# A change to a kernel

A Trainium2 kernel in raw Bass. Each change is traced through the code before it is run; then its result is given, and at the end why.

## The inputs

From the reference program:

~~~python
kernel_name = 'mk_adj_preln_d1_adj_r2_6c73da'
_drawn_inputs = setup_inputs
def setup_inputs(seed: int=0):
    np.random.seed(seed)
    _w = jnp.asarray
    def _rec_inputs():
        import jax
        import jax.numpy as jnp
        _gk = jax.random.key(seed)
        x = -0.0005207 + 1.001 * jax.random.normal(jax.random.fold_in(_gk, 1), (16, 512, 128), jnp.float32)
        _a = jax.random.bernoulli(jax.random.fold_in(_gk, 2), 0.03125, (16, 512, 512))
        _a = jnp.logical_or(_a, jnp.swapaxes(_a, -1, -2))
        _a = jnp.logical_or(_a, jnp.eye(512, dtype=bool))
        _af = _a.astype(jnp.float32)
        _af = _af * jax.random.uniform(jax.random.fold_in(_gk, 3), (16, 512, 512), jnp.float32, 0.05, 1)
        adj = _af
        return (x, adj)
    x, adj = _rec_inputs()
    def _L0_gnn_setup():
        import jax, jax.numpy as jnp
        import numpy as np
        B, N, F = (8, 512, 128)
        OUT, REL = (128, 16)
        NADJ = 7
        key = jax.random.key(seed)
        k0, k1, k2, k3, k4 = jax.random.split(key, 5)
        features = jax.random.normal(k0, (B, N, F), dtype=jnp.float32)
        A1 = jax.random.uniform(k1, (B, N, N), dtype=jnp.float32)
        A2 = jax.random.uniform(k2, (B, N, N), dtype=jnp.float32)
        W = jax.random.normal(k3, (NADJ, F + REL, OUT), dtype=jnp.float32) * 0.05
        W_edges = jnp.ones((NADJ, REL), dtype=jnp.float32)
        b = jax.random.uniform(k4, (N, OUT), dtype=jnp.float32, minval=-0.05, maxval=0.05)
        return {'features': features, 'A1': A1, 'A2': A2, 'W': W, 'W_edges': W_edges, 'b': b}
    _L0_gnn_all = _L0_gnn_setup()
    _L0_gnn_in = {k: v for k, v in _L0_gnn_all.items() if k in ('W', 'W_edges', 'b')}
    del _L0_gnn_all
    return {'x': x, 'adj': adj, 'L0_gnn_W': _L0_gnn_in['W'], 'L0_gnn_W_edges': _L0_gnn_in['W_edges'], 'L0_gnn_b': _L0_gnn_in['b']}
def setup_inputs(seed=0):
    import zlib
    import numpy as np
    out = dict(_drawn_inputs(seed))
    spreads = {'L0_gnn_W_edges': (1.0, 0.2)}
    factors = {'L0_gnn_b': 8.0}
    for name, (base, spread) in spreads.items():
        noise = np.random.default_rng([zlib.crc32(name.encode()), seed]).standard_normal(out[name].shape)
        drawn = base * np.exp(spread * noise) if base else spread * noise
        out[name] = jnp.asarray(drawn.astype(out[name].dtype))
    for name, factor in factors.items():
        out[name] = (out[name] * factor).astype(out[name].dtype)
    return out
~~~

## The kernel

This version passes the check below.

~~~python
from contextlib import ExitStack
import concourse.bass as bass
from concourse import mybir
def gnn_layer(nc, x, adj, W, W_edges, bias, out):
    fp32 = mybir.dt.float32
    fp32r = mybir.dt.float32r
    ALU = mybir.AluOpType
    ACT = mybir.ActivationFunctionType
    B, N, F = x.shape
    R, FE, O = W.shape
    REL = FE - F
    P = 128
    C = N // P
    EPS = 1e-5
    FWD, BWD, EYE = (0, 1), (3, 4), (2, 5, 6)
    ORDER = (*EYE, *BWD, *FWD)
    BANK = {r: s % 3 for s, r in enumerate(ORDER)}
    BEFORE = {}
    for s, r in enumerate(ORDER):
        earlier = [q for q in ORDER[:s] if BANK[q] == BANK[r]]
        BEFORE[r] = (earlier[-1], 0) if earlier else ([q for q in ORDER if BANK[q] == BANK[r]][-1], 1)
    K4 = 4
    KB = 2 * K4
    RANK1 = (*FWD, *BWD)
    ctx = ExitStack()
    with ctx:
        def sb(name, shape, dt=fp32):
            return ctx.enter_context(nc.sbuf_tensor(name, shape, dt))
        def bank(name):
            return ctx.enter_context(nc.psum_tensor(name, [P, N], fp32))
        def sem(name):
            return ctx.enter_context(nc.semaphore(name))
        def pair(make, name, *args):
            return [make(f"{name}{q}", *args) for q in range(2)]
        ident = sb("ident", [P, P])
        minus_half, eps, minus_one = (sb(s, [P, C]) for s in ("minus_half", "eps", "minus_one"))
        ones = sb("ones", [P, C, 2])
        w_sb = sb("w_sb", [P, R, O])
        w_hi = sb("w_hi", [P, R, O], fp32r)
        w_lo = sb("w_lo", [P, R, O], fp32r)
        we_sb = sb("we_sb", [REL, R, O])
        wedge = sb("wedge", [REL, R])
        c_col = sb("c_col", [P, R])
        c_parts = sb("c_parts", [P, len(RANK1), KB])
        c_rows = sb("c_rows", [KB, len(RANK1), O], fp32r)
        bias_sb = sb("bias_sb", [P, C, O])
        a_sb = pair(sb, "a_sb", [P, C, N])
        a_hi = pair(sb, "a_hi", [P, C, N], fp32r)
        a_lo = pair(sb, "a_lo", [P, C, N], fp32r)
        at_hi = pair(sb, "at_hi", [P, C, N], fp32r)
        at_lo = pair(sb, "at_lo", [P, C, N], fp32r)
        x_sb = pair(sb, "x_sb", [P, C, F])
        xb_sb = pair(sb, "xb_sb", [P, C, F])
        h_sb = pair(sb, "h_sb", [P, C, F])
        h_hi = pair(sb, "h_hi", [P, C, F], fp32r)
        h_lo = pair(sb, "h_lo", [P, C, F], fp32r)
        ht_hi = pair(sb, "ht_hi", [P, N], fp32r)
        ht_lo = pair(sb, "ht_lo", [P, N], fp32r)
        stats = pair(sb, "stats", [P, C, 6])
        mean_var = pair(sb, "mean_var", [P, C, 2])
        var_eps = pair(sb, "var_eps", [P, C])
        neg_mean = pair(sb, "neg_mean", [P, C])
        rstd = pair(sb, "rstd", [P, C])
        shift = pair(sb, "shift", [P, C])
        sums = pair(sb, "sums", [P, 2, C])
        sum_parts = pair(sb, "sum_parts", [P, C, 2, K4])
        fwd_hi = sb("fwd_hi", [P, N], fp32r)
        fwd_lo = sb("fwd_lo", [P, N], fp32r)
        bwd_hi = sb("bwd_hi", [P, N], fp32r)
        bwd_lo = sb("bwd_lo", [P, N], fp32r)
        sum_rows = sb("sum_rows", [KB, N], fp32r)
        best = sb("best", [P, N])
        o_sb = pair(sb, "o_sb", [P, C, O])
        at_ps = pair(bank, "at_ps")
        misc_ps = bank("misc_ps")
        fwd_ps = bank("fwd_ps")
        bwd_ps = bank("bwd_ps")
        rel_ps = [bank(f"rel_ps{q}") for q in range(3)]
        w_loaded, we_loaded, wedge_loaded, bias_loaded = (
            sem(s) for s in ("w_loaded", "we_loaded", "wedge_loaded", "bias_loaded"))
        a_loaded = [[sem(f"a_loaded{q}_{j}") for j in range(C)] for q in range(2)]
        x_loaded = pair(sem, "x_loaded")
        out_stored = pair(sem, "out_stored")
        ident_zeroed, ident_ready, consts_ready = sem("ident_zeroed"), sem("ident_ready"), sem("consts_ready")
        c_multiplied, c_ready, c_zeroed, c_hi_ready, c_split = (
            sem(s) for s in ("c_multiplied", "c_ready", "c_zeroed", "c_hi_ready", "c_split"))
        c_turned, c_rows_ready = sem("c_turned"), sem("c_rows_ready")
        w_hi_ready, w_lo_ready = sem("w_hi_ready"), sem("w_lo_ready")
        bn_done, mean_var_ready, ve_ready, rstd_ready, shift_ready = (
            sem(s) for s in ("bn_done", "mean_var_ready", "ve_ready", "rstd_ready", "shift_ready"))
        h_ready, h_hi_ready, h_lo_ready = sem("h_ready"), sem("h_hi_ready"), sem("h_lo_ready")
        h_turned, ht_hi_ready, ht_lo_ready = sem("h_turned"), sem("ht_hi_ready"), sem("ht_lo_ready")
        a_hi_ready = [sem(f"a_hi_ready{j}") for j in range(C)]
        a_lo_ready = [sem(f"a_lo_ready{j}") for j in range(C)]
        a_turned = [sem(f"a_turned{i}") for i in range(C)]
        at_hi_ready = [sem(f"at_hi_ready{i}") for i in range(C)]
        at_lo_ready = [sem(f"at_lo_ready{i}") for i in range(C)]
        sum_hi_ready, sums_split = sem("sum_hi_ready"), sem("sums_split")
        sums_turned, sum_rows_ready = sem("sums_turned"), sem("sum_rows_ready")
        xb_ready = sem("xb_ready")
        fwd_done, fwd_hi_ready, fwd_lo_ready = sem("fwd_done"), sem("fwd_hi_ready"), sem("fwd_lo_ready")
        bwd_done, bwd_hi_ready, bwd_lo_ready = sem("bwd_done"), sem("bwd_hi_ready"), sem("bwd_lo_ready")
        rel_done = [sem(f"rel_done{r}") for r in range(R)]
        joined = [sem(f"joined{r}") for r in range(R)]
        best_turned, out_ready = sem("best_turned"), sem("out_ready")
        def wait(eng, semaphore, count):
            if not isinstance(count, int) or count > 0:
                eng.wait_ge(semaphore, count)
        def after(k, q):
            return (k, 1) if q == 0 else (k + 1, 0)
        def before(k, q):
            return (k, 0) if q == 1 else (k - 1, 1)
        PAIRS = B // 2
        def all_batches(eng, step):
            step(0, 0, True, 2)
            step(0, 1, False, 2)
            with eng.Fori(1, PAIRS - 1) as k:
                step(k, 0, False, 2)
                step(k, 1, False, 2)
            step(PAIRS - 1, 0, False, 1)
            step(PAIRS - 1, 1, False, 0)
        block = ctx.enter_context(nc.Block())
        @block.sync
        def _(sp):
            def load_x(k, q):
                sp.dma_start(x_sb[q][:], x[2 * k + q, :, :].rearrange("(j p) f -> p j f", p=P)).then_inc(x_loaded[q], 16)
            def load_a(k, q, j):
                sp.dma_start(a_sb[q][:, j, :], adj[2 * k + q, j * P:(j + 1) * P, :]).then_inc(a_loaded[q][j], 16)
            def reload(k, q):
                b = 2 * k + q
                sp.wait_ge(h_ready, b + 1)
                sp.wait_ge(xb_ready, b + 1)
                load_x(k + 1, q)
                sp.wait_ge(a_turned[C - 1], b + 1)
                for j in range(C):
                    sp.wait_ge(a_lo_ready[j], b + 1)
                    load_a(k + 1, q, j)
            def store(k, q):
                sp.wait_ge(out_ready, 2 * k + q + 1)
                sp.dma_start(out[2 * k + q, :, :].rearrange("(j p) o -> p j o", p=P), o_sb[q][:]).then_inc(out_stored[q], 16)
            load_x(0, 0)
            for j in range(C):
                load_a(0, 0, j)
            sp.dma_start(we_sb[:], W[:, F:FE, :].rearrange("r d o -> d r o")).then_inc(we_loaded, 16)
            with nc.allow_non_contiguous_dma(reason="a few hundred bytes, once"):
                sp.dma_start(wedge[:], W_edges.rearrange("r d -> d r")).then_inc(wedge_loaded, 16)
            sp.dma_start(w_sb[:], W[:, 0:F, :].rearrange("r f o -> f r o")).then_inc(w_loaded, 16)
            sp.dma_start(bias_sb[:], bias.rearrange("(j p) o -> p j o", p=P)).then_inc(bias_loaded, 16)
            load_x(0, 1)
            for j in range(C):
                load_a(0, 1, j)
            reload(0, 0)
            reload(0, 1)
            with sp.Fori(0, PAIRS - 2) as k:
                store(k, 0)
                reload(k + 1, 0)
                store(k, 1)
                reload(k + 1, 1)
            for k in (PAIRS - 2, PAIRS - 1):
                store(k, 0)
                store(k, 1)
            sp.wait_ge(out_stored[0], 16 * PAIRS)
            sp.wait_ge(out_stored[1], 16 * PAIRS)
        @block.gpsimd
        def _(pool):
            def reciprocal_std(k, q):
                b = 2 * k + q
                pool.wait_ge(mean_var_ready, b + 1)
                wait(pool, h_ready, b - 1)
                pool.tensor_tensor(var_eps[q][:], mean_var[q][:, :, 1], eps[:], ALU.add)
                pool.tensor_tensor(neg_mean[q][:], mean_var[q][:, :, 0], minus_one[:], ALU.mult).then_inc(ve_ready, 1)
                pool.wait_ge(ve_ready, b + 1)
                pool.tensor_tensor(rstd[q][:], var_eps[q][:], minus_half[:], ALU.pow).then_inc(rstd_ready, 1)
                pool.wait_ge(rstd_ready, b + 1)
                pool.tensor_tensor(shift[q][:], neg_mean[q][:], rstd[q][:], ALU.mult).then_inc(shift_ready, 1)
            def split_a(k, q, j):
                b = 2 * k + q
                pool.wait_ge(a_hi_ready[j], b + 1)
                wait(pool, bwd_done, b - 1)
                pool.tensor_tensor(a_lo[q][:, j, :], a_sb[q][:, j, :], a_hi[q][:, j, :].bitcast(fp32),
                                   ALU.subtract).then_inc(a_lo_ready[j], 1)
            def split_h(k, q):
                b = 2 * k + q
                pool.wait_ge(h_hi_ready, b + 1)
                wait(pool, fwd_done, b - 1)
                pool.tensor_tensor(h_lo[q][:], h_sb[q][:], h_hi[q][:].bitcast(fp32),
                                   ALU.subtract).then_inc(h_lo_ready, 1)
            def add_bias(k, q):
                b = 2 * k + q
                pool.wait_ge(x_loaded[q], 16 * (k + 1))
                wait(pool, out_ready, b - 1)
                pool.tensor_tensor(xb_sb[q][:], x_sb[q][:], bias_sb[:], ALU.add).then_inc(xb_ready, 1)
            def split_sums(k, q):
                b = 2 * k + q
                wait(pool, sums_turned, b - 1)
                pool.wait_ge(a_hi_ready[C - 1], b + 1)
                pool.wait_ge(at_hi_ready[C - 1], b + 1)
                for t in range(2):
                    both = sums[q][:, t, :].unsqueeze(2).to_broadcast([P, C, 2])
                    last = pool.tensor_tensor(sum_parts[q][:, :, t, 0:K4:2].bitcast(fp32r), both, ones[:], ALU.mult)
                last.then_inc(sum_hi_ready, 1)
                pool.wait_ge(sum_hi_ready, b + 1)
                for t in range(2):
                    both = sums[q][:, t, :].unsqueeze(2).to_broadcast([P, C, 2])
                    last = pool.tensor_tensor(sum_parts[q][:, :, t, 1:K4:2], both, sum_parts[q][:, :, t, 0:K4:2],
                                              ALU.subtract)
                last.then_inc(sums_split, 1)
            def step(k, q, first, left):
                split_sums(k, q)
                if left:
                    ahead = after(k, q)
                    reciprocal_std(*ahead)
                    split_a(*ahead, 0)
                    split_a(*ahead, 1)
                    split_h(*ahead)
                    split_a(*ahead, 2)
                    split_a(*ahead, 3)
                    add_bias(*ahead)
            pool.memset(ident[:], 0.0).then_inc(ident_zeroed, 1)
            pool.memset(minus_half[:], -0.5)
            pool.memset(eps[:], EPS)
            pool.memset(minus_one[:], -1.0)
            pool.memset(ones[:], 1.0).then_inc(consts_ready, 1)
            pool.wait_ge(ident_zeroed, 1)
            pool.affine_select(out=ident[:], in_=ident[:], compare_op=ALU.not_equal, fill=1.0, base=0,
                               pattern=[[-1, P]], channel_multiplier=1).then_inc(ident_ready, 1)
            pool.wait_ge(consts_ready, 1)
            reciprocal_std(0, 0)
            for j in range(C):
                split_a(0, 0, j)
            split_h(0, 0)
            pool.wait_ge(bias_loaded, 16)
            add_bias(0, 0)
            all_batches(pool, step)
        @block.scalar
        def _(act):
            def round_a(k, q, j):
                b = 2 * k + q
                act.wait_ge(a_loaded[q][j], 16 * (k + 1))
                wait(act, bwd_done, b - 1)
                wait(act, sums_split, b - 1)
                act.activation(a_hi[q][:, j, :], a_sb[q][:, j, :], ACT.Copy,
                               accum_out=sums[q][:, 0, j:j + 1]).then_inc(a_hi_ready[j], 1)
            def round_at(k, q, i):
                b = 2 * k + q
                act.wait_ge(a_turned[i], b + 1)
                wait(act, fwd_done, b - 1)
                act.activation(at_hi[q][:, i, :], at_ps[i % 2][:], ACT.Copy,
                               accum_out=sums[q][:, 1, i:i + 1]).then_inc(at_hi_ready[i], 1)
            def normalise(k, q):
                b = 2 * k + q
                act.wait_ge(x_loaded[q], 16 * (k + 1))
                act.wait_ge(shift_ready, b + 1)
                wait(act, h_lo_ready, b - 1)
                wait(act, h_turned, b - 1)
                for j in range(C):
                    last = act.activation(h_sb[q][:, j, :], x_sb[q][:, j, :], ACT.Relu,
                                          bias=shift[q][:, j:j + 1], scale=rstd[q][:, j:j + 1])
                last.then_inc(h_ready, 1)
            def round_ht(k, q):
                b = 2 * k + q
                act.wait_ge(h_turned, b + 1)
                wait(act, rel_done[EYE[-1]], b - 1)
                act.activation(ht_hi[q][:], misc_ps[:], ACT.Copy).then_inc(ht_hi_ready, 1)
            def round_fwd(b):
                act.wait_ge(fwd_done, b + 1)
                wait(act, rel_done[FWD[-1]], b)
                act.activation(fwd_hi[:], fwd_ps[:], ACT.Copy).then_inc(fwd_hi_ready, 1)
            def round_bwd(b):
                act.wait_ge(bwd_done, b + 1)
                wait(act, rel_done[BWD[-1]], b)
                act.activation(bwd_hi[:], bwd_ps[:], ACT.Copy).then_inc(bwd_hi_ready, 1)
            def rows_of_sums(b):
                act.wait_ge(sums_turned, b + 1)
                wait(act, rel_done[FWD[-1]], b)
                act.activation(sum_rows[:], misc_ps[0:KB, :], ACT.Copy).then_inc(sum_rows_ready, 1)
            def join_first(b):
                r = ORDER[0]
                act.wait_ge(rel_done[r], b + 1)
                wait(act, best_turned, b)
                act.activation(best[:], rel_ps[BANK[r]][:], ACT.Identity,
                               bias=c_col[:, r:r + 1]).then_inc(joined[r], 1)
            def step(k, q, first, left):
                b = 2 * k + q
                if left:
                    ahead = after(k, q)
                    round_a(*ahead, 0)
                    round_a(*ahead, 1)
                    normalise(*ahead)
                    round_at(*ahead, 0)
                round_bwd(b)
                if left:
                    round_a(*ahead, 2)
                    round_a(*ahead, 3)
                    round_at(*ahead, 1)
                rows_of_sums(b)
                round_fwd(b)
                join_first(b)
                if left:
                    round_at(*ahead, 2)
                    round_at(*ahead, 3)
                    round_ht(*ahead)
            for j in range(C):
                round_a(0, 0, j)
            normalise(0, 0)
            for i in range(C):
                round_at(0, 0, i)
            round_ht(0, 0)
            act.wait_ge(w_loaded, 16)
            act.activation(w_hi[:], w_sb[:], ACT.Copy).then_inc(w_hi_ready, 1)
            act.wait_ge(c_turned, 1)
            act.activation(c_rows[:].rearrange("k r o -> k (r o)"), rel_ps[0][0:KB, :],
                           ACT.Copy).then_inc(c_rows_ready, 1)
            act.wait_ge(c_ready, 1)
            all_batches(act, step)
        @block.vector
        def _(dve):
            def moments(k, q):
                b = 2 * k + q
                dve.wait_ge(x_loaded[q], 16 * (k + 1))
                for j in range(C):
                    last = dve.bn_stats(stats[q][:, j, :], x_sb[q][:, j, :])
                last.then_inc(bn_done, 1)
            def mean_and_variance(k, q):
                for j in range(C):
                    last = dve.bn_aggr(mean_var[q][:, j, :], stats[q][:, j, :])
                last.then_inc(mean_var_ready, 1)
            def round_h(k, q):
                b = 2 * k + q
                dve.wait_ge(h_ready, b + 1)
                wait(dve, fwd_done, b - 1)
                dve.tensor_copy(h_hi[q][:], h_sb[q][:]).then_inc(h_hi_ready, 1)
            def split_at(k, q, i):
                b = 2 * k + q
                dve.wait_ge(at_hi_ready[i], b + 1)
                wait(dve, fwd_done, b - 1)
                dve.tensor_tensor(at_lo[q][:, i, :], at_ps[i % 2][:], at_hi[q][:, i, :].bitcast(fp32),
                                  ALU.subtract).then_inc(at_lo_ready[i], 1)
            def split_ht(k, q):
                b = 2 * k + q
                dve.wait_ge(ht_hi_ready, b + 1)
                wait(dve, rel_done[EYE[-1]], b - 1)
                dve.tensor_tensor(ht_lo[q][:], misc_ps[:], ht_hi[q][:].bitcast(fp32),
                                  ALU.subtract).then_inc(ht_lo_ready, 1)
            def split_fwd(b):
                dve.wait_ge(fwd_hi_ready, b + 1)
                dve.tensor_tensor(fwd_lo[:], fwd_ps[:], fwd_hi[:].bitcast(fp32),
                                  ALU.subtract).then_inc(fwd_lo_ready, 1)
            def split_bwd(b):
                dve.wait_ge(bwd_hi_ready, b + 1)
                dve.tensor_tensor(bwd_lo[:], bwd_ps[:], bwd_hi[:].bitcast(fp32),
                                  ALU.subtract).then_inc(bwd_lo_ready, 1)
            def join(b, s):
                r = ORDER[s]
                dve.wait_ge(rel_done[r], b + 1)
                dve.wait_ge(joined[ORDER[s - 1]], b + 1)
                if r in EYE:
                    dve.scalar_tensor_tensor(out=best[:], in0=rel_ps[BANK[r]][:], scalar=c_col[:, r:r + 1],
                                             in1=best[:], op0=ALU.add, op1=ALU.max).then_inc(joined[r], 1)
                else:
                    dve.tensor_tensor(best[:], rel_ps[BANK[r]][:], best[:], ALU.max).then_inc(joined[r], 1)
            def finish(k, q):
                b = 2 * k + q
                dve.wait_ge(best_turned, b + 1)
                dve.wait_ge(xb_ready, b + 1)
                wait(dve, out_stored[q], 16 * k)
                dve.tensor_tensor(o_sb[q][:].rearrange("p j o -> p (j o)"), misc_ps[:],
                                  xb_sb[q][:].rearrange("p j o -> p (j o)"), ALU.add).then_inc(out_ready, 1)
            def step(k, q, first, left):
                b = 2 * k + q
                if left:
                    ahead = after(k, q)
                    split_at(*ahead, 0)
                if not first:
                    finish(*before(k, q))
                split_bwd(b)
                if left:
                    split_at(*ahead, 1)
                    round_h(*ahead)
                split_fwd(b)
                if left:
                    split_at(*ahead, 2)
                join(b, 1)
                join(b, 2)
                if left:
                    split_at(*ahead, 3)
                join(b, 3)
                join(b, 4)
                if left:
                    split_ht(*ahead)
                join(b, 5)
                if left > 1:
                    moments(k + 1, q)
                    dve.wait_ge(bn_done, b + 3)
                join(b, 6)
                if left > 1:
                    mean_and_variance(k + 1, q)
            dve.memset(c_parts[:], 0.0).then_inc(c_zeroed, 1)
            moments(0, 0)
            dve.wait_ge(bn_done, 1)
            mean_and_variance(0, 0)
            round_h(0, 0)
            moments(0, 1)
            dve.wait_ge(bn_done, 2)
            mean_and_variance(0, 1)
            dve.wait_ge(c_multiplied, 1)
            dve.tensor_copy(c_col[:], rel_ps[0][:, 0:R]).then_inc(c_ready, 1)
            dve.wait_ge(c_ready, 1)
            dve.wait_ge(c_zeroed, 1)
            for s, (r0, r1) in enumerate((FWD, BWD)):
                last = dve.tensor_copy(c_parts[:, 2 * s:2 * s + 2, K4 * s:K4 * s + 2].bitcast(fp32r),
                                       c_col[:, r0:r1 + 1].unsqueeze(2).to_broadcast([P, 2, 2]))
            last.then_inc(c_hi_ready, 1)
            dve.wait_ge(c_hi_ready, 1)
            for s, (r0, r1) in enumerate((FWD, BWD)):
                last = dve.tensor_tensor(c_parts[:, 2 * s:2 * s + 2, K4 * s + 2:K4 * s + 4],
                                         c_col[:, r0:r1 + 1].unsqueeze(2).to_broadcast([P, 2, 2]),
                                         c_parts[:, 2 * s:2 * s + 2, K4 * s:K4 * s + 2], ALU.subtract)
            last.then_inc(c_split, 1)
            for i in range(C):
                split_at(0, 0, i)
            split_ht(0, 0)
            dve.wait_ge(w_hi_ready, 1)
            dve.tensor_tensor(w_lo[:], w_sb[:], w_hi[:].bitcast(fp32), ALU.subtract).then_inc(w_lo_ready, 1)
            all_batches(dve, step)
            finish(PAIRS - 1, 1)
        @block.tensor
        def _(pe):
            def turn_a(k, q, i):
                b = 2 * k + q
                if i == 0:
                    for j in range(C):
                        pe.wait_ge(a_loaded[q][j], 16 * (k + 1))
                wait(pe, at_lo_ready[(i - 2) % C], b + 1 if i >= 2 else b)
                for j in range(C):
                    last = pe.transpose(at_ps[i % 2][:, j * P:(j + 1) * P], a_sb[q][:, j, i * P:(i + 1) * P], ident[:])
                last.then_inc(a_turned[i], 1)
            def turn_h(k, q):
                b = 2 * k + q
                pe.wait_ge(h_ready, b + 1)
                wait(pe, sum_rows_ready, b)
                for j in range(C):
                    last = pe.transpose(misc_ps[:, j * P:(j + 1) * P], h_sb[q][:, j, :], ident[:])
                last.then_inc(h_turned, 1)
            def turn_sums(k, q):
                b = 2 * k + q
                pe.wait_ge(sums_split, b + 1)
                wait(pe, out_ready, b)
                for j in range(C):
                    last = pe.transpose(misc_ps[0:KB, j * P:(j + 1) * P],
                                        sum_parts[q][:, j, :, :].rearrange("p t k -> p (t k)"), ident[:])
                last.then_inc(sums_turned, 1)
            def turn_best(k, q, last_batch=False):
                b = 2 * k + q
                pe.wait_ge(joined[ORDER[-1]], b + 1)
                if last_batch:
                    pe.wait_ge(sum_rows_ready, b + 1)
                else:
                    pe.wait_ge(ht_lo_ready, b + 2)
                for j in range(C):
                    last = pe.transpose(misc_ps[:, j * P:(j + 1) * P], best[:, j * P:(j + 1) * P], ident[:])
                last.then_inc(best_turned, 1)
            def passes(out, w_hi_, w_lo_, m_hi, m_lo, start, stop):
                pe.matmul(out, w_hi_, m_hi, start=start, stop=False)
                pe.matmul(out, w_hi_, m_lo, start=False, stop=False)
                return pe.matmul(out, w_lo_, m_hi, start=False, stop=stop)
            def bwd(k, q, j):
                b = 2 * k + q
                if j == 0:
                    pe.wait_ge(h_hi_ready, b + 1)
                    pe.wait_ge(h_lo_ready, b + 1)
                    wait(pe, bwd_lo_ready, b)
                pe.wait_ge(a_hi_ready[j], b + 1)
                pe.wait_ge(a_lo_ready[j], b + 1)
                last = passes(bwd_ps[:], h_hi[q][:, j, :], h_lo[q][:, j, :], a_hi[q][:, j, :], a_lo[q][:, j, :],
                              j == 0, j == C - 1)
                if j == C - 1:
                    last.then_inc(bwd_done, 1)
            def fwd(k, q, i):
                b = 2 * k + q
                if i == 0:
                    wait(pe, fwd_lo_ready, b)
                pe.wait_ge(at_hi_ready[i], b + 1)
                pe.wait_ge(at_lo_ready[i], b + 1)
                last = passes(fwd_ps[:], h_hi[q][:, i, :], h_lo[q][:, i, :], at_hi[q][:, i, :], at_lo[q][:, i, :],
                              i == 0, i == C - 1)
                if i == C - 1:
                    last.then_inc(fwd_done, 1)
            def relation(k, q, r):
                b = 2 * k + q
                prior, back = BEFORE[r]
                wait(pe, joined[prior], b + 1 - back)
                if r == EYE[0]:
                    pe.wait_ge(ht_hi_ready, b + 1)
                    pe.wait_ge(ht_lo_ready, b + 1)
                elif r == BWD[0]:
                    pe.wait_ge(bwd_hi_ready, b + 1)
                    pe.wait_ge(bwd_lo_ready, b + 1)
                    pe.wait_ge(sum_rows_ready, b + 1)
                elif r == FWD[0]:
                    pe.wait_ge(fwd_hi_ready, b + 1)
                    pe.wait_ge(fwd_lo_ready, b + 1)
                m_hi, m_lo = ((ht_hi[q], ht_lo[q]) if r in EYE else (bwd_hi, bwd_lo) if r in BWD else (fwd_hi, fwd_lo))
                to = rel_ps[BANK[r]][:]
                last = passes(to, w_hi[:, r, :], w_lo[:, r, :], m_hi[:], m_lo[:], True, r in EYE)
                if r not in EYE:
                    last = pe.matmul(to, c_rows[:, RANK1.index(r), :], sum_rows[:], start=False, stop=True)
                last.then_inc(rel_done[r], 1)
            def step(k, q, first, left):
                ahead = after(k, q)
                bwd(k, q, 0)
                bwd(k, q, 1)
                if left:
                    turn_a(*ahead, 0)
                bwd(k, q, 2)
                if not first:
                    turn_best(*before(k, q))
                bwd(k, q, 3)
                fwd(k, q, 0)
                if left:
                    turn_a(*ahead, 1)
                fwd(k, q, 1)
                fwd(k, q, 2)
                turn_sums(k, q)
                fwd(k, q, 3)
                relation(k, q, EYE[0])
                if left:
                    turn_a(*ahead, 2)
                relation(k, q, EYE[1])
                relation(k, q, EYE[2])
                if left:
                    turn_a(*ahead, 3)
                relation(k, q, BWD[0])
                relation(k, q, BWD[1])
                if left:
                    turn_h(*ahead)
                relation(k, q, FWD[0])
                relation(k, q, FWD[1])
            pe.wait_ge(we_loaded, 16)
            pe.wait_ge(wedge_loaded, 16)
            for r in range(R):
                last = pe.matmul(rel_ps[0][:, r:r + 1], we_sb[:, r, :], wedge[:, r:r + 1], start=True, stop=True)
            last.then_inc(c_multiplied, 1)
            pe.wait_ge(ident_ready, 1)
            for i in range(C):
                turn_a(0, 0, i)
            turn_h(0, 0)
            pe.wait_ge(c_split, 1)
            for s in range(len(RANK1)):
                last = pe.transpose(rel_ps[0][0:KB, s * O:(s + 1) * O], c_parts[:, s, :], ident[:])
            last.then_inc(c_turned, 1)
            pe.wait_ge(c_rows_ready, 1)
            pe.wait_ge(w_hi_ready, 1)
            pe.wait_ge(w_lo_ready, 1)
            all_batches(pe, step)
            turn_best(PAIRS - 1, 1, last_batch=True)
_INS = ["x", "adj", "L0_gnn_W", "L0_gnn_W_edges", "L0_gnn_b"]
def kernel(**inputs):
    import numpy as np
    import concourse.bacc as bacc
    from concourse import mybir
    from concourse.bass_utils import run_bass_kernel_spmd
    nc = bacc.Bacc("TRN2", target_bir_lowering=False, num_devices=1)
    arrays, args = {}, []
    for name in _INS:
        a = np.ascontiguousarray(inputs[name])
        arrays[f"in_{name}"] = a
        args.append(nc.dram_tensor(f"in_{name}", a.shape, mybir.dt.from_np(a.dtype), kind="ExternalInput").ap())
    out = nc.dram_tensor("out", inputs["x"].shape, mybir.dt.float32, kind="ExternalOutput").ap()
    gnn_layer(nc, *args, out)
    r = run_bass_kernel_spmd(nc, [arrays], core_ids=[0])
    return r.results[0]["out"]
~~~

## The check

Each version is built for the chip and then run in the instruction-level simulator with its race detector on. The run must end, and the outputs must be finite and agree with the reference within bounds. A version can fail by a data race, a semaphore race, a deadlock, NaN or inf, wrong values, a read of memory that it has not written, or a refusal by the build. The simulator fills memory that was never written with NaN and refuses most reads of bytes that still belong to an earlier tile.

## Change 1, to the kernel above

~~~diff
--- before.py
+++ after.py
@@ -20,7 +20,6 @@
         earlier = [q for q in ORDER[:s] if BANK[q] == BANK[r]]
         BEFORE[r] = (earlier[-1], 0) if earlier else ([q for q in ORDER if BANK[q] == BANK[r]][-1], 1)
     K4 = 4
-    KB = 2 * K4
     RANK1 = (*FWD, *BWD)
     ctx = ExitStack()
     with ctx:
@@ -33,6 +32,7 @@
         def pair(make, name, *args):
             return [make(f"{name}{q}", *args) for q in range(2)]
         ident = sb("ident", [P, P])
+        ident_r = sb("ident_r", [P, P], fp32r)
         minus_half, eps, minus_one = (sb(s, [P, C]) for s in ("minus_half", "eps", "minus_one"))
         ones = sb("ones", [P, C, 2])
         w_sb = sb("w_sb", [P, R, O])
@@ -41,8 +41,8 @@
         we_sb = sb("we_sb", [REL, R, O])
         wedge = sb("wedge", [REL, R])
         c_col = sb("c_col", [P, R])
-        c_parts = sb("c_parts", [P, len(RANK1), KB])
-        c_rows = sb("c_rows", [KB, len(RANK1), O], fp32r)
+        c_parts = sb("c_parts", [P, len(RANK1), P], fp32r)
+        c_rows = sb("c_rows", [P, len(RANK1), O], fp32r)
         bias_sb = sb("bias_sb", [P, C, O])
         a_sb = pair(sb, "a_sb", [P, C, N])
         a_hi = pair(sb, "a_hi", [P, C, N], fp32r)
@@ -63,12 +63,12 @@
         rstd = pair(sb, "rstd", [P, C])
         shift = pair(sb, "shift", [P, C])
         sums = pair(sb, "sums", [P, 2, C])
-        sum_parts = pair(sb, "sum_parts", [P, C, 2, K4])
+        sum_parts = pair(sb, "sum_parts", [P, C, P], fp32r)
         fwd_hi = sb("fwd_hi", [P, N], fp32r)
         fwd_lo = sb("fwd_lo", [P, N], fp32r)
         bwd_hi = sb("bwd_hi", [P, N], fp32r)
         bwd_lo = sb("bwd_lo", [P, N], fp32r)
-        sum_rows = sb("sum_rows", [KB, N], fp32r)
+        sum_rows = sb("sum_rows", [P, N], fp32r)
         best = sb("best", [P, N])
         o_sb = pair(sb, "o_sb", [P, C, O])
         at_ps = pair(bank, "at_ps")
@@ -82,6 +82,7 @@
         x_loaded = pair(sem, "x_loaded")
         out_stored = pair(sem, "out_stored")
         ident_zeroed, ident_ready, consts_ready = sem("ident_zeroed"), sem("ident_ready"), sem("consts_ready")
+        ident_r_ready, parts_zeroed = sem("ident_r_ready"), sem("parts_zeroed")
         c_multiplied, c_ready, c_zeroed, c_hi_ready, c_split = (
             sem(s) for s in ("c_multiplied", "c_ready", "c_zeroed", "c_hi_ready", "c_split"))
         c_turned, c_rows_ready = sem("c_turned"), sem("c_rows_ready")
@@ -197,13 +198,13 @@
                 pool.wait_ge(at_hi_ready[C - 1], b + 1)
                 for t in range(2):
                     both = sums[q][:, t, :].unsqueeze(2).to_broadcast([P, C, 2])
-                    last = pool.tensor_tensor(sum_parts[q][:, :, t, 0:K4:2].bitcast(fp32r), both, ones[:], ALU.mult)
+                    last = pool.tensor_tensor(sum_parts[q][:, :, K4 * t:K4 * t + K4:2], both, ones[:], ALU.mult)
                 last.then_inc(sum_hi_ready, 1)
                 pool.wait_ge(sum_hi_ready, b + 1)
                 for t in range(2):
                     both = sums[q][:, t, :].unsqueeze(2).to_broadcast([P, C, 2])
-                    last = pool.tensor_tensor(sum_parts[q][:, :, t, 1:K4:2], both, sum_parts[q][:, :, t, 0:K4:2],
-                                              ALU.subtract)
+                    last = pool.tensor_tensor(sum_parts[q][:, :, K4 * t + 1:K4 * t + K4:2], both,
+                                              sum_parts[q][:, :, K4 * t:K4 * t + K4:2].bitcast(fp32), ALU.subtract)
                 last.then_inc(sums_split, 1)
             def step(k, q, first, left):
                 split_sums(k, q)
@@ -212,8 +213,8 @@
                     reciprocal_std(*ahead)
                     split_a(*ahead, 0)
                     split_a(*ahead, 1)
+                    split_a(*ahead, 2)
                     split_h(*ahead)
-                    split_a(*ahead, 2)
                     split_a(*ahead, 3)
                     add_bias(*ahead)
             pool.memset(ident[:], 0.0).then_inc(ident_zeroed, 1)
@@ -225,12 +226,15 @@
             pool.affine_select(out=ident[:], in_=ident[:], compare_op=ALU.not_equal, fill=1.0, base=0,
                                pattern=[[-1, P]], channel_multiplier=1).then_inc(ident_ready, 1)
             pool.wait_ge(consts_ready, 1)
+            for q in range(2):
+                last = pool.memset(sum_parts[q][:].bitcast(fp32), 0.0)
+            last.then_inc(parts_zeroed, 1)
             reciprocal_std(0, 0)
-            for j in range(C):
-                split_a(0, 0, j)
-            split_h(0, 0)
+            pool.wait_ge(w_hi_ready, 1)
+            pool.tensor_tensor(w_lo[:], w_sb[:], w_hi[:].bitcast(fp32), ALU.subtract).then_inc(w_lo_ready, 1)
             pool.wait_ge(bias_loaded, 16)
             add_bias(0, 0)
+            pool.wait_ge(parts_zeroed, 1)
             all_batches(pool, step)
         @block.scalar
         def _(act):
@@ -273,7 +277,7 @@
             def rows_of_sums(b):
                 act.wait_ge(sums_turned, b + 1)
                 wait(act, rel_done[FWD[-1]], b)
-                act.activation(sum_rows[:], misc_ps[0:KB, :], ACT.Copy).then_inc(sum_rows_ready, 1)
+                act.activation(sum_rows[:], misc_ps[:], ACT.Copy).then_inc(sum_rows_ready, 1)
             def join_first(b):
                 r = ORDER[0]
                 act.wait_ge(rel_done[r], b + 1)
@@ -286,13 +290,13 @@
                     ahead = after(k, q)
                     round_a(*ahead, 0)
                     round_a(*ahead, 1)
-                    normalise(*ahead)
                     round_at(*ahead, 0)
                 round_bwd(b)
                 if left:
                     round_a(*ahead, 2)
+                    round_at(*ahead, 1)
+                    normalise(*ahead)
                     round_a(*ahead, 3)
-                    round_at(*ahead, 1)
                 rows_of_sums(b)
                 round_fwd(b)
                 join_first(b)
@@ -303,14 +307,17 @@
             for j in range(C):
                 round_a(0, 0, j)
             normalise(0, 0)
-            for i in range(C):
-                round_at(0, 0, i)
-            round_ht(0, 0)
+            round_at(0, 0, 0)
+            round_at(0, 0, 1)
             act.wait_ge(w_loaded, 16)
             act.activation(w_hi[:], w_sb[:], ACT.Copy).then_inc(w_hi_ready, 1)
+            act.wait_ge(ident_ready, 1)
+            act.activation(ident_r[:], ident[:], ACT.Copy).then_inc(ident_r_ready, 1)
+            round_at(0, 0, 2)
+            round_at(0, 0, 3)
+            round_ht(0, 0)
             act.wait_ge(c_turned, 1)
-            act.activation(c_rows[:].rearrange("k r o -> k (r o)"), rel_ps[0][0:KB, :],
-                           ACT.Copy).then_inc(c_rows_ready, 1)
+            act.activation(c_rows[:].rearrange("k r o -> k (r o)"), rel_ps[0][:], ACT.Copy).then_inc(c_rows_ready, 1)
             act.wait_ge(c_ready, 1)
             all_batches(act, step)
         @block.vector
@@ -395,33 +402,39 @@
                 join(b, 6)
                 if left > 1:
                     mean_and_variance(k + 1, q)
-            dve.memset(c_parts[:], 0.0).then_inc(c_zeroed, 1)
+            dve.memset(c_parts[:].bitcast(fp32), 0.0).then_inc(c_zeroed, 1)
             moments(0, 0)
             dve.wait_ge(bn_done, 1)
             mean_and_variance(0, 0)
+            for j in range(C):
+                dve.wait_ge(a_hi_ready[j], 1)
+                dve.tensor_tensor(a_lo[0][:, j, :], a_sb[0][:, j, :], a_hi[0][:, j, :].bitcast(fp32),
+                                  ALU.subtract).then_inc(a_lo_ready[j], 1)
             round_h(0, 0)
-            moments(0, 1)
-            dve.wait_ge(bn_done, 2)
-            mean_and_variance(0, 1)
+            dve.wait_ge(h_hi_ready, 1)
+            dve.tensor_tensor(h_lo[0][:], h_sb[0][:], h_hi[0][:].bitcast(fp32), ALU.subtract).then_inc(h_lo_ready, 1)
+            split_at(0, 0, 0)
+            split_at(0, 0, 1)
             dve.wait_ge(c_multiplied, 1)
             dve.tensor_copy(c_col[:], rel_ps[0][:, 0:R]).then_inc(c_ready, 1)
             dve.wait_ge(c_ready, 1)
             dve.wait_ge(c_zeroed, 1)
             for s, (r0, r1) in enumerate((FWD, BWD)):
-                last = dve.tensor_copy(c_parts[:, 2 * s:2 * s + 2, K4 * s:K4 * s + 2].bitcast(fp32r),
+                last = dve.tensor_copy(c_parts[:, 2 * s:2 * s + 2, K4 * s:K4 * s + 2],
                                        c_col[:, r0:r1 + 1].unsqueeze(2).to_broadcast([P, 2, 2]))
             last.then_inc(c_hi_ready, 1)
+            split_at(0, 0, 2)
             dve.wait_ge(c_hi_ready, 1)
             for s, (r0, r1) in enumerate((FWD, BWD)):
                 last = dve.tensor_tensor(c_parts[:, 2 * s:2 * s + 2, K4 * s + 2:K4 * s + 4],
                                          c_col[:, r0:r1 + 1].unsqueeze(2).to_broadcast([P, 2, 2]),
-                                         c_parts[:, 2 * s:2 * s + 2, K4 * s:K4 * s + 2], ALU.subtract)
+                                         c_parts[:, 2 * s:2 * s + 2, K4 * s:K4 * s + 2].bitcast(fp32), ALU.subtract)
             last.then_inc(c_split, 1)
-            for i in range(C):
-                split_at(0, 0, i)
+            split_at(0, 0, 3)
             split_ht(0, 0)
-            dve.wait_ge(w_hi_ready, 1)
-            dve.tensor_tensor(w_lo[:], w_sb[:], w_hi[:].bitcast(fp32), ALU.subtract).then_inc(w_lo_ready, 1)
+            moments(0, 1)
+            dve.wait_ge(bn_done, 2)
+            mean_and_variance(0, 1)
             all_batches(dve, step)
             finish(PAIRS - 1, 1)
         @block.tensor
@@ -447,8 +460,8 @@
                 pe.wait_ge(sums_split, b + 1)
                 wait(pe, out_ready, b)
                 for j in range(C):
-                    last = pe.transpose(misc_ps[0:KB, j * P:(j + 1) * P],
-                                        sum_parts[q][:, j, :, :].rearrange("p t k -> p (t k)"), ident[:])
+                    last = pe.matmul(misc_ps[:, j * P:(j + 1) * P], sum_parts[q][:, j, :], ident_r[:],
+                                     start=True, stop=True)
                 last.then_inc(sums_turned, 1)
             def turn_best(k, q, last_batch=False):
                 b = 2 * k + q
@@ -536,18 +549,21 @@
                     turn_h(*ahead)
                 relation(k, q, FWD[0])
                 relation(k, q, FWD[1])
+            pe.wait_ge(ident_ready, 1)
+            turn_a(0, 0, 0)
+            turn_a(0, 0, 1)
             pe.wait_ge(we_loaded, 16)
             pe.wait_ge(wedge_loaded, 16)
             for r in range(R):
                 last = pe.matmul(rel_ps[0][:, r:r + 1], we_sb[:, r, :], wedge[:, r:r + 1], start=True, stop=True)
             last.then_inc(c_multiplied, 1)
-            pe.wait_ge(ident_ready, 1)
-            for i in range(C):
-                turn_a(0, 0, i)
             turn_h(0, 0)
+            turn_a(0, 0, 2)
+            turn_a(0, 0, 3)
             pe.wait_ge(c_split, 1)
+            pe.wait_ge(ident_r_ready, 1)
             for s in range(len(RANK1)):
-                last = pe.transpose(rel_ps[0][0:KB, s * O:(s + 1) * O], c_parts[:, s, :], ident[:])
+                last = pe.matmul(rel_ps[0][:, s * O:(s + 1) * O], c_parts[:, s, :], ident_r[:], start=True, stop=True)
             last.then_inc(c_turned, 1)
             pe.wait_ge(c_rows_ready, 1)
             pe.wait_ge(w_hi_ready, 1)
~~~

### Trace

1. The hunks, in order.
- `KB` goes. `ident_r` (fp32r) is new. `c_parts`, `c_rows`, `sum_parts` and `sum_rows` grow to 128 columns or rows, and the parts become fp32r.
- `ident_r_ready` and `parts_zeroed` are new semaphores.
- `split_sums` writes columns 4t to 4t+3 of `sum_parts[q][:, j, :]`.
- Pool step: `split_a(*ahead, 2)` goes before `split_h`.
- Pool prologue: zeroes `sum_parts`, loses the batch-0 `split_a` and `split_h`, gains `w_lo`.
- ACT: `rows_of_sums` copies all of `misc_ps`. `normalise` moves after `round_at(*ahead, 1)`. The prologue puts `w_hi` and `ident_r` between `round_at` 1 and 2.
- DVE prologue: gains batch-0 `a_lo` and `h_lo`, interleaves `split_at` with the `c` work, loses `w_lo`, and ends with `split_ht` and `moments(0, 1)`.
- PE: `turn_sums` and the `c` turn become fp32r matmuls against `ident_r`, and the prologue is reordered.

2. Shapes and arithmetic. `sum_parts[q][:, :, K4 * t:K4 * t + K4:2]` is [128, 4, 2], matching `both` and `ones`. With t=0 the hi columns are 0 and 2 and the lo columns 1 and 3; with t=1 they are 4, 6 and 5, 7. `c_parts` holds hi, hi, lo, lo in columns 0–3 for FWD and 4–7 for BWD. The four products are therefore hi·hi, lo·hi, hi·lo and lo·lo, as before. A matmul computes `lhsT.T @ rhs`, so against the identity it transposes. Rows 8 to 127 come from zeroed columns on both operands and add 0. The arithmetic holds.

3. First writes. Is every column of the widened operands written? `pool.memset(sum_parts[q][:].bitcast(fp32), 0.0)` covers both buffers, and `pool.wait_ge(parts_zeroed, 1)` stands before `all_batches`. The last memset carries the increment, and PE reads only after `sums_split`. `c_parts` is zeroed under `c_zeroed`, which DVE awaits before writing the hi columns. `ident_r` is read after `ident_r_ready`. Nothing unwritten is read. An fp32 memset feeds an fp32r matmul; zeros are the same bits in either type, and whether the builder demands an fp32r producer is not shown.

4. Banks. Each new matmul writes 128 columns of one bank with `start=True, stop=True`. That clears bits, not data, and nothing accumulates there afterwards, so the four slices survive. Growth in SBUF is about 6 KiB against a total near 150 KiB.

5. Can the prologue deadlock?
- PE: `turn_a` 0 and 1, the `c` multiply, then `turn_h` on `h_ready` 1.
- ACT reaches `normalise` after four `round_a`, and `shift_ready` comes from Pool, which needs only `mean_var_ready` 1 from DVE.
- DVE passes `a_lo`, `round_h`, `h_lo`, and `split_at` 0 and 1, so PE's `turn_a(0, 0, 2)` gets `at_lo_ready[0]` and ACT's `round_at` 2 follows.
- `split_at(0, 0, 2)` then lets `c_split` through, PE raises `c_turned`, and ACT raises `c_rows_ready`.
- Pool's `w_lo` needs `w_hi_ready`, raised after `round_at` 1, which does not depend on Pool again.

Every wait has a producer ahead of it.

6. Middle trip of the steady state. ACT's `round_at(*ahead, 1)` needs PE's `turn_a(*ahead, 1)`, after `bwd` 3 and `fwd` 0. `normalise` needs `shift_ready` from Pool's start of step. Pool's `split_a` 2 needs `a_hi_ready[2]`, raised before `normalise`, and `split_h` follows DVE's `round_h`. No circle appears. The last step has `left` 0 and skips all of this.

7. Semaphores with two writers. `a_lo_ready[j]` and `h_lo_ready` now take increment 1 from DVE and the rest from Pool. Pool's second needs `a_hi_ready[j]` 2, raised by ACT after `act.wait_ge(c_turned, 1)`. That descends from `c_split`, later in the FIFO Vector queue than the `a_lo` increments. For `h_lo_ready`, Pool awaits `h_hi_ready` 2, from a still later Vector instruction. The values cannot swap.

8. Waits that went with the removed DVE block. Previously `w_lo` was DVE's last prologue instruction, after `split_ht(0, 0)`. So PE's `pe.wait_ge(w_lo_ready, 1)` also meant that `split_ht` had read `misc_ps`. Now `w_lo_ready` comes from Pool after `w_hi_ready` only. What else orders that read of `misc_ps` before the next PE write of the bank?

9. The next PE write to `misc_ps` is `turn_sums(0, 0)`, since `turn_best` is skipped when `first`. Its waits are `pe.wait_ge(sums_split, b + 1)`, value 1, and `wait(pe, out_ready, b)`, which with b = 0 emits nothing. The producer of `sums_split` awaits `a_hi_ready[3]` and `at_hi_ready[3]`, both from ACT before `round_ht`.

10. Earlier PE waits, one by one.
- `c_split` is raised before `split_at(0, 0, 3)` and so before `split_ht`.
- `c_rows_ready` follows ACT's `round_ht`, so it covers the `ht_hi` read, not DVE's.
- `bwd` takes `h_hi_ready`, `h_lo_ready`, `a_hi_ready` and `a_lo_ready`, all earlier.
- `turn_a(0, 1, 0)` waits on `at_lo_ready[2]` 1 and `turn_a(0, 1, 1)` on `at_lo_ready[3]` 1. The latter is the instruction just in front of `split_ht` in the Vector queue.
- `fwd` 0 to 2 wait on `at_lo_ready` 0 to 2.

The first PE wait on `ht_lo_ready` is in `relation(k, q, EYE[0])`, after `turn_sums`, and `turn_best` awaits it only from the second step.

11. So `dve.tensor_tensor(ht_lo[q][:], misc_ps[:], ...)` for batch 0 and the matmuls of `turn_sums(0, 0)` over all of `misc_ps` have no ordering. The two engines run independently, and the Trainium skill's PSUM page counts a TensorE write against a VectorE read of one bank and quadrant as a collision. Later batches are covered: `turn_best` takes `ht_lo_ready` b + 2, and `turn_sums` then takes `out_ready`.

12. Weighing. The twelve `bwd` matmuls and more in front of `turn_sums` may give DVE time, so values may well survive. A detector that works from ordering would still report the pair in the first batch. No earlier fault was found; the fp32 memset under fp32r operands is the remaining doubt about the build. The forecast is a data race on `misc_ps` between `split_ht(0, 0)` and `turn_sums(0, 0)`.

Verdict before the run: it fails with a data race (chance of passing: 10 in 100).

### Result

The version failed with a data race.

~~~text
PsumBankConflict: PSUM bank conflict (core 0): PE WRITE(misc_ps) and the earlier DVE READ(misc_ps) both use PSUM bank 2, partitions 0-31, and nothing orders them: the earlier instruction is DVE instruction #25 and engine PE is only synchronized with DVE instructions through #24.
Prior Instruction I-779 : DVE TensorTensor wait:S[ht_hi_ready]>=1 out=[dt.float32r@ht_lo0_set:[[512, 128], [1, 512]]] in=[dt.float32@misc_ps_set:[[512, 128], [1, 512]], dt.float32@ht_hi0_set:[[512, 128], [1, 512]]] op=AluOpType.subtract  update:S[ht_lo_ready]++1
Current Instruction I-1208 :  PE Matmult wait:S[sums_split]>=1 out=[dt.float32@misc_ps_set:[[512, 128], [1, 128]]] in=[dt.float32r@ident_r_set:[[128, 128], [1, 128]], dt.float32r@sum_parts0_set:[[512, 128], [1, 128]]] start_tensor_calc=True stop_tensor_calc=True tile_size=(128, 128) tile_position=(0, 0) 
~~~

## Trying a fix

Steps 8 to 11 already found this fault. The message's DVE instruction #25, I-779, is `split_ht(0, 0)` reading `misc_ps`; the PE write, I-1208, is in `turn_sums(0, 0)`. PE's synchronization with DVE ends at #24. PE must wait for `ht_lo_ready` 1 before the batches.

~~~diff
--- before.py
+++ after.py
@@ -569,4 +569,5 @@
             pe.wait_ge(w_hi_ready, 1)
             pe.wait_ge(w_lo_ready, 1)
+            pe.wait_ge(ht_lo_ready, 1)
             all_batches(pe, step)
             turn_best(PAIRS - 1, 1, last_batch=True)
~~~

The increment on `split_ht(0, 0)` now precedes every batch matmul, including `turn_sums(0, 0)`. Its chain needs `turn_h`, all four `turn_a`, and `round_ht`, whose PE producers stand before the new wait, so no circle forms. Later batches keep the order through `turn_best` and `out_ready`. The main remaining risk is a later fault hidden by the first report, perhaps around the two writers of `a_lo_ready` and `h_lo_ready`; their increments appear ordered. Chance of passing: 88 in 100.

The patched version passed the check.

The run confirms that the wait removes the conflict and that no deadlock or count fault follows; the patched version was not run on a chip. It cures the fault with more order than needed: batch 0's `bwd`, the early `fwd` and `turn_a(0, 1, 0)` now also wait for `split_ht(0, 0)`, giving up that overlap. "PE must wait for `ht_lo_ready` 1 before the batches" is too strong: a wait inside `turn_sums(0, 0)`, before its first matmul, would do.

## Why change 1 failed

The deciding rule is in the message and in the Trainium skill's page on PSUM: two engines on one bank and quadrant need ordering. Before the change, DVE computed `w_lo` after `split_ht(0, 0)`, so `pe.wait_ge(w_lo_ready, 1)` protected the read. The page says that an overlapping TensorE write and VectorE read raises `PSUM_COLLISION` and mostly gives the reader wrong data. The hazard is real on a chip.

The trace in hindsight. The forecast before the first run was right, and steps 8 to 11 decided it and hold. Step 3's doubt about an fp32 memset under fp32r operands is settled as to the build: the program was built and simulated, and the patched version passed with those lines unchanged. Step 7's two-writer semaphores also stand unchanged in the patched version. Step 12's remark that values may survive rests on timing and was not tested. No second fault showed.

To carry over. When an instruction moves to another engine, list every wait on its semaphore and check what earlier work of the old queue that wait also proved finished, especially in the first trip, where a helper such as `wait` emits nothing for a count of 0.
